# A change to a kernel

A Trainium2 kernel in Tile for eight cores. Each change is traced through the code before it is run; then its result is given, and at the end why.

## The inputs

From the reference program:

~~~python
kernel_name = 'mk_xattn_ffn_d1_seqx_r4_c909bc'
~~~

The reference program's inputs, by name, type and shape, before any split over the cores:

~~~text
x: bfloat16 [8, 256, 512]
ctx_2048: bfloat16 [8, 256, 512]
L0_xattn_Wq: bfloat16 [256, 256]
L0_xattn_bq: bfloat16 [256]
L0_xattn_Wk: bfloat16 [256, 256]
L0_xattn_bk: bfloat16 [256]
L0_xattn_Wv: bfloat16 [256, 256]
L0_xattn_bv: bfloat16 [256]
L0_xattn_Wo: bfloat16 [256, 256]
L0_xattn_bo: bfloat16 [256]
L0_ffn_rms_weight: bfloat16 [512]
L0_ffn_router_w: bfloat16 [512, 8]
L0_ffn_w_gate: bfloat16 [8, 512, 256]
L0_ffn_w_up: bfloat16 [8, 512, 256]
L0_ffn_w_down: bfloat16 [8, 256, 512]
L0_ffn_sw_gate: bfloat16 [512, 256]
L0_ffn_sw_up: bfloat16 [512, 256]
L0_ffn_sw_down: bfloat16 [256, 512]
~~~

## The kernel

This version passes the check below.

~~~python
import contextlib
import concourse.bass as bass
from concourse import mybir
from concourse.masks import make_identity
from concourse.replica_groups import get_hbm_peer
F32 = mybir.dt.float32
BF = mybir.dt.bfloat16
ACT = mybir.ActivationFunctionType
ALU = mybir.AluOpType
PAIR = ("core_a", "core_b")
C, T, E, F = 256, 512, 8, 256
EN = mybir.EngineType
ORDERED = {EN.PE, EN.Activation, EN.DVE, EN.SP, EN.Pool}
SHIFT = 64.0
CHANNEL = 35.75
QMAX, KSUM = 7.0, 80.0
RC_MAX = 1e29
CAP = 64
GROUPS = [list(range(8))]
def input_shard_spec():
    spec = {"x": (PAIR, None, None), "ctx_2048": (PAIR, None, None)}
    for n in ("Wq", "Wk", "Wv", "Wo"):
        spec["L0_xattn_" + n] = ("hbm", None)
    for n in ("bq", "bk", "bv", "bo"):
        spec["L0_xattn_" + n] = ("hbm",)
    return spec
def kernel(tc, ins, outs):
    nc = tc.nc
    out = outs[0]
    with tc.sbuf_pool(name="sb", bufs=1) as sb, tc.psum_pool(name="ps", bufs=1) as ps, tc.manual_schedule(engines=ORDERED):
        tiles = {}
        def sbt(shape, dt, name):
            if name not in tiles:
                tiles[name] = sb.tile(shape, dt, name=name)
            return tiles[name]
        def bank(name, tag="mm", dt=F32, shape=(128, T)):
            return ps.tile(list(shape), dt, name=name, tag=tag, bufs={"s": 3, "av": 1, "mm": 1}[tag])
        stack = contextlib.ExitStack()
        x_sb = [sbt([128, 2, T], BF, f"x_sb{b}") for b in range(2)]
        c_sb = [sbt([128, 2, T], BF, f"c_sb{b}") for b in range(2)]
        xo = sbt([128, 2, T], BF, "xo")
        wn = {k: sbt([128, C], BF, "wn_" + k) for k in "qkvo"}
        brow = sbt([2, C], BF, "brow")
        brow2 = sbt([2, T], BF, "brow2")
        warm = sbt([128, T], BF, "warm")
        nc.vector.memset(warm[:], 0.0)
        nc.vector.memset(brow[:], 0.0)
        ones = sbt([128, 1], BF, "ones")
        nc.gpsimd.memset(ones[:], 1.0)
        nc.vector.memset(brow2[:], 0.0)
        by_head = sbt([128, 128], BF, "by_head")
        nc.vector.memset(by_head[:], 0.0)
        for h in range(4):
            nc.vector.memset(by_head[32 * h : 32 * h + 32, 32 * h : 32 * h + 32], 1.0)
        pm = sbt([128, 2, 2], F32, "pm")
        for j, v in enumerate((1.0 / CHANNEL, -1.0 / CHANNEL, 1e-20, -1e-20)):
            nc.vector.memset(pm[:, j // 2, j % 2 : j % 2 + 1], v)
        def rows(ap):
            return ap.rearrange("(a p) t -> p a t", p=128)
        def load_w(eng, k):
            return eng.dma_start(out=wn[k][:], in_=ins["L0_xattn_W" + k][:, :])
        def row1(n):
            return ins[n][:].rearrange("(o c) -> o c", o=1)
        def behind(d, prior):
            tc.add_manual_dep(d.ins, prior.ins.name, mybir.DependencyInfo(mybir.DependencyClass.Sync, mybir.DependencyReason.DATA), reason="bulk loads behind urgent ones")
        for ct in range(2):
            nc.sync.dma_start(out=x_sb[0][:, ct], in_=ins["x"][0, ct * 128 : ct * 128 + 128, :])
        load_w(nc.sync, "k")
        nc.sync.dma_start(out=c_sb[0][:], in_=rows(ins["ctx_2048"][0]))
        load_w(nc.sync, "q")
        load_w(nc.sync, "v")
        ident = sbt([128, 128], BF, "ident")
        for j, n in enumerate(("L0_xattn_bq", "L0_xattn_bk")):
            nc.gpsimd.dma_start(
                out=brow[j : j + 1, 0:C].rearrange("o (h k) -> o h k", k=32)[:, :, 0:16],
                in_=ins[n][:].rearrange("(o h k) -> o h k", o=1, k=16),
            )
        make_identity(nc, ident[:])
        mhalf = sbt([128, 2], F32, "mhalf")
        nc.gpsimd.memset(mhalf[:], -0.5)
        nc.sync.dma_start(out=x_sb[1][:], in_=rows(ins["x"][1]))
        nc.sync.dma_start(out=c_sb[1][:], in_=rows(ins["ctx_2048"][1]))
        load_w(nc.sync, "o")
        rw = sbt([128, 4, E], BF, "rw")
        wg = sbt([128, 9, 4, F], BF, "wg")
        wu = sbt([128, 9, 4, F], BF, "wu")
        wd = sbt([128, 9, 2, T], BF, "wd")
        nc.sync.dma_start(out=wg[:, 8], in_=rows(ins["L0_ffn_sw_gate"][:, :]))
        nc.sync.dma_start(out=wu[:, 8], in_=rows(ins["L0_ffn_sw_up"][:, :]))
        member = nc.sync.partition_id() % 2
        for b in range(2):
            nc.sync.dma_start(out=xo[:, b], in_=ins["x"][b, bass.ds(member * 128, 128), :])
        nc.sync.dma_start(out=rw[:], in_=rows(ins["L0_ffn_router_w"][:, :]))
        for e0 in range(0, 8, 2):
            for n, t in (("L0_ffn_w_gate", wg), ("L0_ffn_w_up", wu)):
                nc.sync.dma_start(out=t[:, e0 : e0 + 2], in_=ins[n][e0 : e0 + 2].rearrange("e (a p) f -> p e a f", p=128))
        def load_down(prior):
            behind(nc.sync.dma_start(out=wd[:, 8], in_=rows(ins["L0_ffn_sw_down"][:, :])), prior)
            for e0 in range(0, 8, 2):
                nc.sync.dma_start(out=wd[:, e0 : e0 + 2], in_=ins["L0_ffn_w_down"][e0 : e0 + 2].rearrange("e (a p) f -> p e a f", p=128))
        bqk = sbt([128, 2, 2], F32, "bqk")
        bvo = sbt([128, 2], F32, "bvo")
        rmsw = sbt([128, 4], F32, "rmsw")
        v_sb = [sbt([128, 4, 8, 17], BF, f"v_sb{b}") for b in range(2)]
        upto = sbt([128, 128], BF, "upto")
        slots = sbt([128, CAP, E], BF, "slots")
        wcomb = [sbt([128, 128], BF, f"wcomb{b}") for b in range(2)]
        sel = sbt([128, 8, 128], BF, "sel")
        wqT = sbt([128, 2, 2, 4, 32], BF, "wqT")
        wkT = sbt([128, 2, 2, 4, 32], BF, "wkT")
        wvT = sbt([128, 2, 128], BF, "wvT")
        woT = sbt([128, 2, 128], BF, "woT")
        nc.vector.memset(wkT[:, :, :, :, 16:32], 0.0)
        nc.vector.memset(wqT[:, :, :, :, 16:32], 0.0)
        def transpose_w(name, dst, padded, eng, tag):
            pt = bank("wt_ps", tag, BF, (128, 2, 128))
            for ct in range(2):
                nc.tensor.transpose(pt[:, ct], wn[name][:, ct * 128 : ct * 128 + 128], ident[:])
            if padded:
                o = dst[:, :, :, :, 0:16].rearrange("p a g h k -> p a (g h) k")
                i = pt[:].rearrange("p a (gh k) -> p a gh k", k=16)
            else:
                o, i = dst[:], pt[:]
            if eng == "act":
                nc.scalar.copy(out=o, in_=i)
            else:
                nc.vector.tensor_copy(out=o, in_=i)
        xn = x_sb
        ln = {}
        def ln1_stats(b, cts=(0, 1)):
            st = sbt([128, 2, 6], F32, f"st1_{b}")
            mv = sbt([128, 2, 2], F32, f"mv1_{b}")
            ve = sbt([128, 2], F32, f"ve1_{b}")
            r = sbt([128, 2], F32, f"r1_{b}")
            for ct in cts:
                nc.vector.bn_stats(out=st[:, ct], in_=x_sb[b][:, ct])
                nc.vector.bn_aggr(out=mv[:, ct], in_=st[:, ct])
                nc.gpsimd.tensor_scalar(out=ve[:, ct : ct + 1], in0=mv[:, ct, 1:2], scalar1=1e-5, scalar2=None, op0=ALU.add)
                nc.gpsimd.tensor_tensor(out=r[:, ct : ct + 1], in0=ve[:, ct : ct + 1], in1=mhalf[:, 0:1], op=ALU.pow)
            ln[b] = mv, r
        def ln1_apply(b):
            mv, r = ln[b]
            for ct in range(2):
                nc.vector.tensor_scalar(out=xn[b][:, ct], in0=x_sb[b][:, ct], scalar1=mv[:, ct, 0:1], scalar2=r[:, ct : ct + 1], op0=ALU.subtract, op1=ALU.mult)
        qT = [sbt([128, 2, T], BF, f"qT{b}") for b in range(2)]
        kT = [sbt([128, 2, T], BF, f"kT{b}") for b in range(2)]
        pq = {}
        def proj_qk(b, g, j, eng, tag, pre=0):
            src, w = ((xn, wqT), (c_sb, wkT))[j]
            p = pq[b, g, j] = bank("qk_ps", tag)
            for _ in range(pre):
                nc.tensor.matmul(p[:], lhsT=warm[:, 0:128], rhs=warm[:], start=True, stop=True)
            for ct in range(2):
                nc.tensor.matmul(p[:], lhsT=w[:, ct, g].rearrange("p h k -> p (h k)"), rhs=src[b][:, ct], start=ct == 0, stop=ct == 1)
            if eng:
                evac_qk(b, g, j, eng)
        def first_qk(j):
            src, w = ((xn, wqT), (c_sb, wkT))[j]
            p = pq["first", j] = [bank("qk2_ps", tg) for tg in (("s", "s"), ("s", "mm"))[j]]
            for ct in range(2):
                for hf in ((1, 0), (0, 1))[j]:
                    nc.tensor.matmul(p[hf][:, 0:C], lhsT=w[:, ct, 0].rearrange("p h k -> p (h k)"), rhs=src[0][:, ct, hf * C : hf * C + C], start=ct == 0, stop=ct == 1)
        qc = [sbt([128, 2, T], BF, f"qc{b}") for b in range(2)]
        q0 = sbt([128, T], BF, "q0")
        k0 = sbt([128, 128], BF, "k0")
        ka = sbt([128, 128], BF, "ka")
        kmx = sbt([128, 4], F32, "kmx")
        qmx = sbt([128, 4], F32, "qmx")
        k0mx = sbt([128, 1], F32, "k0mx")
        X = mybir.AxisListType.X
        def largest(out_ap, in_ap):
            nc.vector.tensor_reduce(out=out_ap, in_=in_ap, axis=X, op=ALU.max, apply_absolute_value=True)
        def limits(b, g):
            i = 2 * b + g
            largest(kmx[:, i : i + 1], kT[b][:, g])
            lim = sbt([128, 2], F32, f"lim{i}")
            nc.vector.scalar_tensor_tensor(out=lim[:], in0=pm[:, 0], scalar=kmx[:, i : i + 1], in1=pm[:, 1], op0=ALU.mult, op1=ALU.add)
            nc.vector.reciprocal(lim[:], lim[:])
        def hold(b, g):
            lim = sbt([128, 2], F32, f"lim{2 * b + g}")
            nc.vector.tensor_scalar(out=qc[b][:, g], in0=qT[b][:, g], scalar1=lim[:, 0:1], scalar2=lim[:, 1:2], op0=ALU.min, op1=ALU.max)
        def first_k():
            p, bias = pq["first", 1], bqk[:, 1, 0:1]
            nc.scalar.activation(ka[:], p[0][:, 0:128], ACT.Abs, bias=bias)
            nc.scalar.activation(kT[0][:, 0, 0:128], p[0][:, 0:128], ACT.Identity, bias=bias)
        def first_q():
            p, dst, bias = pq["first", 0], qT[0], bqk[:, 0, 0:1]
            bs = bank("bs_ps", "av", F32, (128, 128))
            nc.tensor.matmul(bs[:], lhsT=by_head[:], rhs=ka[:], start=True, stop=True)
            nc.scalar.activation(dst[:, 0, 0:C], p[0][:, 0:C], ACT.Identity, bias=bias)
            nc.vector.tensor_scalar(out=dst[:, 0, C:T], in0=p[1][:, 0:C], scalar1=bias, scalar2=None, op0=ALU.add)
            nc.vector.scalar_tensor_tensor(out=k0[:], in0=bs[:], scalar=KSUM, in1=kT[0][:, 0, 0:128], op0=ALU.is_le, op1=ALU.mult)
            nc.vector.tensor_scalar(out=q0[:], in0=dst[:, 0], scalar1=QMAX, scalar2=-QMAX, op0=ALU.min, op1=ALU.max)
            p, bias = pq["first", 1], bqk[:, 1, 0:1]
            nc.scalar.activation(kT[0][:, 0, 128:C], p[0][:, 128:C], ACT.Identity, bias=bias)
            nc.scalar.activation(kT[0][:, 0, C:T], p[1][:, 0:C], ACT.Identity, bias=bias)
            nc.vector.tensor_reduce(out=k0mx[:], in_=bs[:], axis=X, op=ALU.max)
        def evac_qk(b, g, j, eng):
            p, dst = pq[b, g, j], (qT, kT)[j]
            bias = bqk[:, j, g : g + 1]
            cut = {"act": T, "dve": 0, "both": 264}[eng]
            if cut:
                nc.scalar.activation(dst[b][:, g, 0:cut], p[:, 0:cut], ACT.Identity, bias=bias)
            if cut < T:
                nc.vector.tensor_scalar(out=dst[b][:, g, cut:], in0=p[:, cut:], scalar1=bias, scalar2=None, op0=ALU.add)
        def proj_v(b, tag):
            p = bank("v_ps", tag, F32, (128, 4, 128))
            for st in range(4):
                for ct in range(2):
                    nc.tensor.matmul(p[:, st], lhsT=c_sb[b][:, ct, st * 128 : st * 128 + 128], rhs=wvT[:, ct], start=st == 0 and ct == 0, stop=ct == 1, skip_group_check=True)
            nc.vector.tensor_copy(out=v_sb[b][:, :, :, 0:16], in_=p[:].rearrange("p s (h k) -> p s h k", k=16))
        o_sb = [sbt([128, 4, 8, 16], BF, f"o_sb{b}") for b in range(2)]
        p_sb, a_ps, sc = {}, {}, {}
        rcs = sbt([128, 64 + 6 + 16], F32, "rcs")
        def scores(n):
            b, g, st = n // 8, n // 4 % 2, n % 4
            if st == 0:
                p_sb[b, g] = sb.tile([128, 4, 4, T], BF, name="p_sb", tag="p_sb", bufs=2)
            s2 = [bank("s_ps", "s", F32, (128, 2, T)) for _ in range(2)]
            for h in range(4):
                nc.tensor.matmul(
                    s2[h // 2][:, h % 2],
                    lhsT=(kT[b][32 * h : 32 * h + 32, g, st * 128 : st * 128 + 128] if n else k0[32 * h : 32 * h + 32]),
                    rhs=(qc[b][32 * h : 32 * h + 32, g] if n else q0[32 * h : 32 * h + 32]),
                    start=True,
                    stop=True,
                )
            sc[n] = s2
        def exps(n, units=(0, 1)):
            b, g, st = n // 8, n // 4 % 2, n % 4
            s2 = sc[n]
            for i in units:
                nc.scalar.activation(p_sb[b, g][:, st, 2 * i : 2 * i + 2], s2[i][:], ACT.Exp, bias=-SHIFT, scale=0.25)
        def av(n):
            b, g, st = n // 8, n // 4 % 2, n % 4
            if st == 0:
                a_ps[b, g] = bank("av_ps", "av", F32, (128, 4, 4, 17))
            a = a_ps[b, g]
            for h in range(4):
                for tt in range(4):
                    nc.tensor.matmul(
                        a[:, tt, h],
                        lhsT=p_sb[b, g][:, st, h, tt * 128 : tt * 128 + 128],
                        rhs=v_sb[b][:, st, 4 * g + h],
                        start=st == 0 and h == 0 and tt == 0,
                        stop=st == 3,
                        skip_group_check=True,
                    )
        def o_evac(b, g):
            a = a_ps[b, g]
            i = 16 * (2 * b + g)
            rc = rcs[:, i : i + 16].rearrange("p (a b c) -> p a b c", a=4, c=1)
            nc.vector.tensor_scalar(out=rc, in0=a[:, :, :, 16:17], scalar1=1e-37, scalar2=None, op0=ALU.max)
            nc.vector.reciprocal(rc, rc)
            nc.vector.tensor_tensor(out=o_sb[b][:, :, 4 * g : 4 * g + 4], in0=a[:, :, :, 0:16], in1=rc.to_broadcast([128, 4, 4, 16]), op=ALU.mult)
        oT = [sbt([128, T], BF, f"oT{b}") for b in range(2)]
        peer = [sbt([128, T], BF, f"peer{b}") for b in range(2)]
        gath = {n: sbt([128, 8, w], BF, "g_" + n) for n, w in (("a0", C + 2), ("a1", C), ("b0", C), ("b1", C))}
        links = {}
        def gather(dst, src, slot):
            cc = links["cc"]
            recv = cc.sems[slot]
            cc.remote_dma_broadcast_einops(dst[:], src[:], remote_sem=recv, repeat="R p f -> S p R f")
            cc.wait_inc(recv, 16, acquire=[dst[:]])
        def swap(dst, src, slot):
            cc = links["cc"]
            recv = cc.sems[slot]
            for arm in tc.SwitchCoreId([EN.Pool]):
                to = get_hbm_peer(arm.pa)
                cc.remote_dma(dst[:], src[:], remote_sem=recv, pid=to.peer_pid, routing_id=to.peer_routing_id, dma_engine_mask=to.peer_dma_mask)
            cc.wait_inc(recv, 16, acquire=[dst[:]])
        x1 = [sbt([128, T], F32, f"x1_{b}") for b in range(2)]
        hT = [sbt([128, 4, 128], BF, f"hT{b}") for b in range(2)]
        wbc = []
        def exchange(b, tag, again=False):
            pt = bank("ot_ps", tag, BF, (128, 4, 128))
            for tt in range(4):
                nc.tensor.transpose(pt[:, tt], o_sb[b][:, tt].rearrange("p h k -> p (h k)"), ident[:])
            nc.vector.tensor_scalar(out=oT[b][:], in0=pt[:].rearrange("p a b -> p (a b)"), scalar1=bvo[:, 0:1], scalar2=None, op0=ALU.add)
            if again:
                gather(links["orc"][:, b], oT[b], b)
            else:
                swap(peer[b], oT[b], b)
        zs, rt, wTs = {}, {}, {}
        def mid_y(b, tag, base=None):
            p = bank("y_ps", tag)
            for j in range(2):
                if base is not None:
                    w, o = woT[:, j], links["orc"][:, b, bass.ds(base + j, 1)].rearrange("p o t -> p (o t)")
                else:
                    w, o = woT[:, bass.ds((mine, other)[j], 1)].rearrange("p o t -> p (o t)"), (oT, peer)[j][b][:]
                nc.tensor.matmul(p[:], lhsT=w, rhs=o, start=j == 0, stop=j == 1)
            ev = nc.vector.scalar_tensor_tensor(out=x1[b][:], in0=p[:], scalar=bvo[:, 1:2], in1=xo[:, b], op0=ALU.add, op1=ALU.add)
            return ev
        def y_own(b, tag):
            p = bank("y_ps", tag)
            nc.tensor.matmul(p[:], lhsT=ident[:], rhs=xo[:, b], start=True, stop=False)
            nc.tensor.matmul(p[:], lhsT=woT[:, bass.ds(mine, 1)].rearrange("p o t -> p (o t)"), rhs=oT[b][:], start=False, stop=False)
            return p
        def y_peer(b, p):
            nc.tensor.matmul(p[:], lhsT=woT[:, bass.ds(other, 1)].rearrange("p o t -> p (o t)"), rhs=peer[b][:], start=False, stop=True)
        def mid_bn(b, src=None):
            st = sbt([128, 6], F32, f"st2_{b}")
            mv = sbt([128, 2], F32, f"mv2_{b}")
            nc.vector.bn_stats(out=st[:], in_=x1[b][:] if src is None else src[:])
            if src is not None:
                nc.scalar.activation(x1[b][:], src[:], ACT.Identity, bias=bvo[:, 1:2])
            nc.vector.bn_aggr(out=mv[:], in_=st[:])
            rb = sbt([128, 1], F32, f"rb_{b}")
            ve = sbt([128, 1], F32, f"ve_{b}")
            nc.gpsimd.tensor_scalar(out=ve[:], in0=mv[:, 1:2], scalar1=1.0 + 1e-6, scalar2=1e-11, op0=ALU.mult, op1=ALU.add)
            nc.gpsimd.tensor_tensor(out=rb[:], in0=ve[:], in1=mhalf[:, 0:1], op=ALU.pow)
            zs[b] = mv, rb
        def mid_z(b, src=None):
            mv, rb = zs[b]
            z = sbt([128, T], BF, f"z{b}")
            nc.vector.tensor_scalar(out=z[:], in0=x1[b][:] if src is None else src[:], scalar1=mv[:, 0:1], scalar2=rb[:], op0=ALU.subtract, op1=ALU.mult)
            zs[b] = z
        def mid_h(b, tag):
            z = zs[b]
            pt = bank("ht_ps", tag, BF, (128, 4, 128))
            for dt in range(4):
                nc.tensor.transpose(pt[:, dt], z[:, dt * 128 : dt * 128 + 128], ident[:])
            nc.vector.tensor_tensor(out=hT[b][:], in0=pt[:], in1=rmsw[:].unsqueeze(2).to_broadcast([128, 4, 128]), op=ALU.mult)
        def mid_h2(b, tags):
            pt = [bank("ht_ps", tag, BF, (128, 2, 128)) for tag in tags]
            for dt in range(4):
                nc.tensor.transpose(pt[dt % 2][:, dt // 2], zs[b][:, dt * 128 : dt * 128 + 128], ident[:])
            for dt in (0, 2):
                nc.scalar.activation(hT[b][:, dt], pt[0][:, dt // 2], ACT.Copy, scale=rmsw[:, dt : dt + 1])
            for dt in (1, 3):
                nc.vector.tensor_scalar(out=hT[b][:, dt], in0=pt[1][:, dt // 2], scalar1=rmsw[:, dt : dt + 1], scalar2=None, op0=ALU.mult)
        def mid_router(b, tag, late=False, half=0.5):
            lp = bank("lg_ps", tag, F32, (128, E))
            for dt in range(4):
                nc.tensor.matmul(lp[:], lhsT=hT[b][:, dt], rhs=rw[:, dt], start=dt == 0, stop=dt == 3)
            lg = sbt([128, E], F32, f"lg{b}")
            m8 = sbt([128, 8], F32, f"m8{b}")
            nm = sbt([128, 1], F32, f"nm{b}")
            msk = sbt([128, E], BF, f"msk{b}")
            mskh = sbt([128, E], BF, f"mskh{b}")
            nc.vector.max(out=m8[:], in_=lp[:])
            nc.vector.tensor_copy(out=lg[:], in_=lp[:])
            nc.vector.tensor_scalar(out=msk[:], in0=lg[:], scalar1=m8[:, 1:2], scalar2=None, op0=ALU.is_ge)
            nc.vector.tensor_scalar(out=nm[:], in0=m8[:, 0:1], scalar1=m8[:, 1:2], scalar2=-0.5, op0=ALU.add, op1=ALU.mult)
            nc.vector.tensor_scalar(out=mskh[:], in0=msk[:], scalar1=half, scalar2=None, op0=ALU.mult)
            if not late:
                mid_router1(b)
        def mid_router1(b):
            rt[b] = sbt([128, E], F32, f"rth{b}")
            nc.scalar.activation(rt[b][:], sbt([128, E], F32, f"lg{b}")[:], ACT.Tanh, bias=sbt([128, 1], F32, f"nm{b}")[:])
        def mid_router2(b):
            nc.vector.scalar_tensor_tensor(out=wcomb[b][:, 0:E], in0=rt[b][:], scalar=1.0, in1=sbt([128, E], BF, f"mskh{b}")[:], op0=ALU.add, op1=ALU.mult)
        def mid_w(b, tag):
            wt = bank("wct_ps", tag, BF, (128, 128))
            wT = sbt([128, 128], BF, f"wT{b}")
            nc.tensor.transpose(wt[:], wcomb[b][:], ident[:])
            nc.vector.tensor_copy(out=wT[:], in_=wt[:])
            wTs[b] = wT
        def mid_bc(b, tag):
            wT = wTs[b]
            for e, tg in ((0, tag), (4, "s")):
                p = bank("wb_ps", tg, F32, (128, 4, 128))
                for j in range(4):
                    nc.tensor.matmul(p[:, j], lhsT=sel[:, e + j], rhs=wT[:], start=j == 0, stop=True, skip_group_check=True)
                nc.scalar.copy(out=wbc[b][:, e : e + 4], in_=p[:])
        aT = []
        order = [8, 0, 1, 2, 3, 4, 5, 6, 7]
        def gu_mm(b, es, tag, part=(0, 4), p=None):
            if p is None:
                p = bank("gu_ps", tag, F32, (128, len(es), 4, 128))
            for j, e in enumerate(es):
                for i in range(*part):
                    w = (wg, wu)[i // 2]
                    ft = i % 2
                    for dt in range(4):
                        nc.tensor.matmul(p[:, j, i], lhsT=w[:, e, dt, ft * 128 : ft * 128 + 128], rhs=hT[b][:, dt], start=dt == 0 and i == 0, stop=dt == 3, skip_group_check=True)
            return b, es, p
        def evac_gu(job):
            b, es, p = job
            gv = sb.tile([128, 1, 4, 128], BF, name="gv", tag="gv", bufs=1)
            nc.scalar.copy(out=gv[:], in_=p[:])
            return b, es, gv
        def act(job):
            b, es, p = job[:3]
            k = len(es)
            g = p[:, :, 0:2]
            th = sb.tile([128, 2, 2, 128], BF, name="th", tag="th", bufs=4)[:, 0:k]
            nc.scalar.activation(th, g, ACT.Tanh, scale=0.5)
            gs = g
            if k == 2:
                gs = sb.tile([128, 2, 2, 128], BF, name="gs", tag="gs", bufs=4)[:]
                nc.scalar.copy(out=gs, in_=g)
            return (*job, th, gs)
        def d1(job):
            b, es, p, th, gs = job
            k = len(es)
            t1 = sb.tile([128, k, 2, 128], BF if k == 2 else F32, name="t1", tag="t1%d" % k, bufs=3)[:]
            nc.vector.scalar_tensor_tensor(out=t1, in0=th, scalar=1.0, in1=p[:, :, 2:4], op0=ALU.add, op1=ALU.mult)
            return b, es, gs, t1
        def d2(job, a8=None):
            b, es, gs, t1 = job
            k = len(es)
            if es == [8]:
                nc.vector.scalar_tensor_tensor(out=aT[b][:, 8:9] if a8 is None else a8[b][:], in0=t1, scalar=0.5, in1=gs, op0=ALU.mult, op1=ALU.mult)
                return None
            t2 = sb.tile([128, 2, 2, 128], BF, name="t2", tag="t2", bufs=3)[:, 0:k]
            nc.vector.tensor_tensor(out=t2, in0=t1, in1=gs, op=ALU.mult)
            return b, es, t2
        def d3(job):
            b, es, t2 = job
            k, e0 = len(es), es[0]
            nc.vector.tensor_tensor(out=aT[b][:, e0 : e0 + k], in0=t2, in1=wbc[b][:, e0 : e0 + k].unsqueeze(2).to_broadcast([128, k, 2, 128]), op=ALU.mult)
        ht = [[sbt([128, E * CAP], BF, f"ht{b}{dt}") for dt in range(4)] for b in range(2)]
        ae = [sbt([128, E, 2, CAP], BF, f"ae{b}") for b in range(2)]
        a8 = [sbt([128, 1, 2, 128], BF, f"a8{b}") for b in range(2)]
        pick = [sbt([128, CAP, E], BF, f"pick{b}") for b in range(2)]
        back = [sbt([128, 4, 128], BF, f"back{b}") for b in range(2)]
        ysb = [[sbt([128, T], BF, f"ysb{b}{i}") for i in range(4)] for b in range(2)]
        def route(b, tag):
            msk = sbt([128, E], BF, f"msk{b}")
            pos = sbt([128, E], BF, f"pos{b}")
            pp = bank("pos_ps", tag, F32, (128, E))
            nc.tensor.matmul(pp[:], lhsT=upto[:], rhs=msk[:], start=True, stop=True)
            nc.vector.tensor_tensor(out=pos[:], in0=pp[:], in1=msk[:], op=ALU.mult)
            nc.vector.tensor_tensor(out=pick[b][:], in0=slots[:], in1=pos[:].unsqueeze(1).to_broadcast([128, CAP, E]), op=ALU.is_equal)
        def crowded(b):
            pos = sbt([128, E], BF, f"pos{b}")
            nc.vector.tensor_scalar(out=rcs[:, 70 + 8 * b : 78 + 8 * b], in0=pos[:], scalar1=RC_MAX / (CAP + 1), scalar2=None, op0=ALU.mult)
        def dispatch(b, dts, tag, engs):
            p = bank("dp_ps", tag, F32, (128, len(dts), E * CAP))
            for j, dt in enumerate(dts):
                nc.tensor.matmul(p[:, j], lhsT=zs[b][:, dt * 128 : dt * 128 + 128], rhs=pick[b][:].rearrange("p s e -> p (s e)"), start=True, stop=True)
            for j, dt in enumerate(dts):
                o, i = ht[b][dt][:].rearrange("p (e s) -> p e s", e=E), p[:, j].rearrange("p (s e) -> p e s", e=E)
                if engs[j] == "act":
                    nc.scalar.activation(o, i, ACT.Copy, scale=rmsw[:, dt : dt + 1])
                else:
                    nc.vector.tensor_scalar(out=o, in0=i, scalar1=rmsw[:, dt : dt + 1], scalar2=None, op0=ALU.mult)
        def gs_mm(b, e0, k, js=None, p=None):
            if p is None:
                p = bank("gs_ps", "s", F32, (128, k, 4, CAP))
            for j in range(*(js or (0, k))):
                e = e0 + j
                for i in range(4):
                    w = (wg, wu)[i // 2]
                    ft = i % 2
                    for dt in range(4):
                        nc.tensor.matmul(p[:, j, i], lhsT=w[:, e, dt, ft * 128 : ft * 128 + 128], rhs=ht[b][dt][:, e * CAP : e * CAP + CAP], start=j % 2 == 0 and i == 0 and dt == 0, stop=dt == 3, skip_group_check=True)
            return b, e0, k, p
        def gs_act(job):
            b, e0, k, p = job
            gs = sb.tile([128, 4, 2, CAP], BF, name="gs", tag="gs", bufs=4)[:, 0:k]
            nc.scalar.activation(gs, p[:, :, 0:2], ACT.Silu)
            return b, e0, k, p, gs
        def gs_ae(job):
            b, e0, k, p, gs = job
            nc.vector.tensor_tensor(out=ae[b][:, e0 : e0 + k], in0=gs, in1=p[:, :, 2:4], op=ALU.mult)
        def shared_act(job):
            b, es, p = job
            gs = sb.tile([128, 2, 2, 128], BF, name="gs", tag="gs", bufs=4)[:, 0:1]
            nc.scalar.activation(gs, p[:, :, 0:2], ACT.Silu)
            return b, p, gs
        def shared_ae(job):
            b, p, gs = job
            nc.vector.tensor_tensor(out=a8[b][:], in0=gs, in1=p[:, :, 2:4], op=ALU.mult)
        def back_p(b):
            pw = sb.tile([128, E, CAP], BF, name="pw", tag="pw", bufs=1)
            nc.vector.tensor_tensor(out=pw[:].rearrange("p e s -> p s e"), in0=pick[b][:], in1=wcomb[b][:, 0:E].unsqueeze(1).to_broadcast([128, CAP, E]), op=ALU.mult)
            return pw
        def back_t(b, pw, tag):
            pt = bank("bk_ps", tag, BF, (128, 4, 128))
            for i in range(4):
                nc.tensor.transpose(pt[:, i], pw[:, 2 * i : 2 * i + 2].rearrange("p e s -> p (e s)"), ident[:])
            nc.vector.tensor_copy(out=back[b][:], in_=pt[:])
        def down_mm(b, pairs, p=None):
            if p is None:
                p = bank("yy_ps", "s", F32, (128, 2, T))
            for i in pairs:
                for ft in range(2):
                    for m in range(2):
                        e = 2 * i + m
                        nc.tensor.matmul(p[CAP * m : CAP * m + CAP, i % 2], lhsT=ae[b][:, e, ft], rhs=wd[:, e, ft], start=ft == 0, stop=ft == 1, skip_group_check=True)
            return p
        def down_half(b, i, cs):
            p = bank("yh_ps", "s", F32, (128, cs.stop - cs.start))
            for ft in range(2):
                for m in range(2):
                    e = 2 * i + m
                    nc.tensor.matmul(p[CAP * m : CAP * m + CAP], lhsT=ae[b][:, e, ft], rhs=wd[:, e, ft, cs], start=ft == 0, stop=ft == 1, skip_group_check=True)
            return p
        def down_evac(b, pairs, p, eng):
            for i in pairs:
                if eng == "act":
                    nc.scalar.copy(out=ysb[b][i][:], in_=p[:, i % 2])
                else:
                    nc.vector.tensor_copy(out=ysb[b][i][:], in_=p[:, i % 2])
        def combine_a(parts):
            if 8 in parts:
                dn_ps["a"] = bank("dn_ps", "av")
            dn = dn_ps["a"]
            for i in parts:
                if i == 8:
                    for ft in range(2):
                        nc.tensor.matmul(dn[:], lhsT=a8[0][:, 0, ft], rhs=wd[:, 8, ft], start=ft == 0, stop=False)
                else:
                    nc.tensor.matmul(dn[:], lhsT=back[0][:, i], rhs=ysb[0][i][:], start=False, stop=i == 3)
            if 3 in parts:
                finish(0, slice(0, C), "a0", dn[:, 0:C])
                finish(0, slice(C, T), "a1", dn[:, C:T])
        def combine(b, cs, tag, name, parts):
            w = cs.stop - cs.start
            if 8 in parts:
                dn_ps[name] = bank("dn_ps", tag, F32, (128, w))
            dn = dn_ps[name]
            for i in parts:
                if i == 8:
                    for ft in range(2):
                        nc.tensor.matmul(dn[:], lhsT=a8[b][:, 0, ft], rhs=wd[:, 8, ft, cs], start=ft == 0, stop=False)
                else:
                    nc.tensor.matmul(dn[:], lhsT=back[b][:, i], rhs=ysb[b][i][:, cs], start=False, stop=i == 3)
            if 3 in parts:
                finish(b, cs, name, dn[:])
        def finish(b, cs, name, dn):
            w = cs.stop - cs.start
            o = sbt(list(gath[name].shape[::2]), BF, "o_" + name)
            nc.vector.tensor_tensor(out=o[:, 0:w], in0=dn, in1=x1[b][:, cs], op=ALU.add)
            send(b, gath[name], o, cs, {"a0": 2, "a1": 3, "b0": 4, "b1": 5}[name])
        def send(b, dst, src, cols, slot):
            gather(dst, src, slot)
            o = out.rearrange("(i b) (m p) t -> b m p i t", b=2, p=128)
            for m in range(2):
                nc.sync.dma_start(out=o[b, m][:, :, cols], in_=dst[:, :, 0 : cols.stop - cols.start].rearrange("p (i m) t -> p i m t", m=2)[:, :, m, :])
        dn_ps = {}
        def down(b, cs, tag, name, es=order):
            w = cs.stop - cs.start
            if es[0] == order[0]:
                dn_ps[name] = bank("dn_ps", tag, F32, (128, w))
            dn = dn_ps[name]
            for e in es:
                for ft in range(2):
                    nc.tensor.matmul(dn[:], lhsT=aT[b][:, e, ft], rhs=wd[:, e, ft, cs], start=e == order[0] and ft == 0, stop=e == order[-1] and ft == 1)
            if es[-1] == order[-1]:
                finish(b, cs, name, dn[:])
        def busy(k, tag):
            p = bank("busy_ps", tag)
            for _ in range(k):
                nc.tensor.matmul(p[:], lhsT=warm[:, 0:128], rhs=warm[:], start=True, stop=True)
        mine = nc.tensor.snap(nc.tensor.partition_id() % 2)
        other = nc.tensor.snap(1 - mine)
        busy(4, "av")
        transpose_w("k", wkT, True, "act", "mm")
        ln1_stats(0)
        busy(1, "av")
        pt = bank("b_ps", "mm", BF, (128, 2, 2))
        for i in range(2):
            nc.tensor.transpose(pt[:, i], brow[:, i * 128 : i * 128 + 128], ident[0:2, 0:2])
        nc.vector.tensor_copy(out=bqk[:], in_=pt[:].rearrange("p g j -> p j g"))
        transpose_w("q", wqT, True, "act", "s")
        first_qk(1)
        ln1_apply(0)
        first_k()
        first_qk(0)
        first_q()
        for b in range(2):
            nc.gpsimd.memset(v_sb[b][:, :, :, 16:17], 1.0)
            nc.gpsimd.memset(wcomb[b][:], 0.0)
        nc.gpsimd.dma_start(out=brow2[0:1, 0:128], in_=row1("L0_xattn_bv"))
        nc.gpsimd.dma_start(out=brow2[0:1, 128:C], in_=row1("L0_xattn_bo"))
        nc.gpsimd.dma_start(out=brow2[1:2, :], in_=row1("L0_ffn_rms_weight"))
        nc.gpsimd.memset(upto[:], 1.0)
        nc.gpsimd.affine_select(out=upto[:], in_=upto[:], pattern=[[1, 128]], base=0, channel_multiplier=-1, compare_op=ALU.is_ge, fill=0.0)
        nc.gpsimd.iota(slots[:], pattern=[[1, CAP], [0, E]], base=1, channel_multiplier=0, allow_small_or_imprecise_dtypes=True)
        nc.gpsimd.memset(sel[:], 1.0)
        nc.gpsimd.affine_select(out=sel[:], in_=sel[:], pattern=[[-1, 8], [0, 128]], base=0, channel_multiplier=1, compare_op=ALU.is_equal, fill=0.0)
        def biases2(tag):
            pt = bank("b_ps", tag, BF, (128, 264))
            for ct in range(2):
                nc.tensor.transpose(pt[:, ct * 128 : ct * 128 + 128], wn["o"][:, ct * 128 : ct * 128 + 128], ident[:])
            for i in range(4):
                nc.tensor.transpose(pt[:, 256 + 2 * i : 258 + 2 * i], brow2[:, i * 128 : i * 128 + 128], ident[0:2, 0:2])
            b = pt[:, 256:264].rearrange("p (i j) -> p i j", j=2)
            nc.vector.tensor_copy(out=woT[:], in_=pt[:, 0:256].rearrange("p (a c) -> p a c", a=2))
            nc.vector.tensor_copy(out=bvo[:], in_=b[:, 0:2, 0])
            nc.vector.tensor_copy(out=rmsw[:], in_=b[:, :, 1])
        def fill(n):
            if n == 0:
                limits(0, 0)
                hold(0, 0)
                transpose_w("v", wvT, False, "dve", "av")
                proj_qk(0, 1, 1, "dve", "mm")
            if n == 1:
                proj_v(0, "av")
                limits(0, 1)
            if n == 2:
                proj_qk(0, 1, 0, "dve", "mm", 1)
                hold(0, 1)
                ln1_stats(1, (0,))
            if n in (3, 4, 5):
                g, j = {3: (0, 1), 4: (1, 1), 5: (0, 0)}[n]
                proj_qk(1, g, j, "dve", "mm", n < 5)
            if n == 3:
                ln1_stats(1, (1,))
            if n == 4:
                ln1_apply(1)
            if n == 5:
                limits(1, 0)
            if n == 6:
                hold(1, 0)
                proj_v(1, "mm")
            if n == 7:
                proj_qk(1, 1, 0, "dve", "mm")
            if n in (8, 12):
                if n == 12:
                    busy(1, "mm")
                    mid_h(0, "mm")
                av(n - 1)
                o_evac((n - 1) // 8, (n - 1) // 4 % 2)
            if n == 8:
                biases2("mm")
            if n == 9:
                exchange(0, "av")
                limits(1, 1)
                hold(1, 1)
                busy(3, "mm")
            if n == 10:
                load_down(mid_y(0, "mm"))
                mid_bn(0)
                largest_q(0)
            if n == 11:
                mid_z(0)
                largest_q(1)
                busy(2, "mm")
            if n == 13:
                busy(3, "mm")
                mid_router(0, "mm", True)
                largest_q(2)
            if n == 14:
                route(0, "mm")
                largest_q(3)
            if n == 15:
                busy(2, "mm")
                dispatch(0, (0,), "mm", ("dve",))
                dispatch(0, (2, 3), "s", ("act", "act"))
                dispatch(0, (1,), "s", ("dve",))
        def largest_q(i):
            largest(qmx[:, i : i + 1], qT[i // 2][:, i % 2])
            if i == 0:
                nc.vector.tensor_scalar(out=rcs[:, 64:65], in0=qmx[:, 0:1], scalar1=RC_MAX / QMAX, scalar2=None, op0=ALU.mult)
                nc.vector.tensor_scalar(out=rcs[:, 65:66], in0=k0mx[:], scalar1=RC_MAX / KSUM, scalar2=None, op0=ALU.mult)
            if i == 3:
                nc.vector.scalar_tensor_tensor(out=rcs[:, 66:70], in0=kmx[:], scalar=RC_MAX / CHANNEL, in1=qmx[:], op0=ALU.mult, op1=ALU.mult)
        def unsafe_flag():
            m = sbt([128, 1], F32, "flag")
            nc.vector.tensor_reduce(out=m[:], in_=rcs[:], axis=X, op=ALU.max)
            oa = sbt([128, C + 2], BF, "o_a0")
            nc.vector.tensor_scalar(out=oa[:, C : C + 2], in0=m[:].to_broadcast([128, 2]), scalar1=0.99 * RC_MAX, scalar2=None, op0=ALU.is_gt)
        def any_unsafe():
            fr = sbt([128, 1], BF, "fl_r")
            fi = sbt([1, 1], mybir.dt.int32, "fl_i")
            nc.vector.tensor_reduce(out=fr[:], in_=gath["a0"][:, :, C], axis=mybir.AxisListType.X, op=ALU.max)
            p = bank("fl_ps", "mm", F32, (1, 1))
            nc.tensor.matmul(p[:], lhsT=fr[:], rhs=ones[:], start=True, stop=True)
            nc.vector.tensor_copy(out=fi[:], in_=p[:])
            return nc.values_load(fi[0:1, 0:1], min_val=0, max_val=256)
        def safe_attention(b):
            for g in range(2):
                for h in range(4):
                    for tt in range(4):
                        s = bank("f_s", "s")
                        nc.tensor.matmul(s[:], lhsT=qT[b][32 * h : 32 * h + 32, g, tt * 128 : tt * 128 + 128], rhs=kT[b][32 * h : 32 * h + 32, g], start=True, stop=True)
                        nm = sb.tile([128, 1], F32, name="f_nm", tag="f_nm", bufs=2)
                        nc.vector.tensor_reduce(out=nm[:], in_=s[:], axis=mybir.AxisListType.X, op=ALU.max)
                        nc.vector.tensor_scalar(out=nm[:], in0=nm[:], scalar1=-0.25, scalar2=None, op0=ALU.mult)
                        pr = sb.tile([128, T], BF, name="f_pr", tag="f_pr", bufs=2)
                        nc.scalar.activation(pr[:], s[:], ACT.Exp, bias=nm[:], scale=0.25)
                        pt = bank("f_pt", "s", BF, (128, 4, 128))
                        for st in range(4):
                            nc.tensor.transpose(pt[:, st], pr[:, st * 128 : st * 128 + 128], ident[:])
                        pT = sb.tile([128, 4, 128], BF, name="f_pT", tag="f_pT", bufs=2)
                        nc.vector.tensor_copy(out=pT[:], in_=pt[:])
                        a = bank("f_a", "av", F32, (128, 17))
                        for st in range(4):
                            nc.tensor.matmul(a[:], lhsT=pT[:, st], rhs=v_sb[b][:, st, 4 * g + h], start=st == 0, stop=st == 3)
                        rc = sb.tile([128, 1], F32, name="f_rc", tag="f_rc", bufs=2)
                        nc.vector.reciprocal(rc[:], a[:, 16:17])
                        nc.vector.tensor_scalar(out=o_sb[b][:, tt, 4 * g + h], in0=a[:, 0:16], scalar1=rc[:], scalar2=None, op0=ALU.mult)
        def again():
            spare = [sb.tile([128, 4, 4, T], BF, name="p_sb", tag="p_sb", bufs=2)[:].rearrange("p a b t -> p (a b t)") for _ in range(2)]
            links["orc"] = spare[0].rearrange("p (b r t) -> p b r t", b=2, r=8)
            aT[:] = [spare[1][:, 0:2304].rearrange("p (e f t) -> p e f t", e=9, f=2)] * 2
            wbc[:] = [spare[1][:, 2304:3328].rearrange("p (e t) -> p e t", e=8)] * 2
            with tc.collective(replica_groups=GROUPS, shared_outs=[links["orc"], *(t[:] for t in gath.values())], sems=6) as cc:
                links["cc"] = cc
                for b in range(2):
                    safe_attention(b)
                    exchange(b, "mm", True)
                    mid_y(b, "mm", nc.tensor.snap((nc.tensor.partition_id() // 2) * 2))
                    mid_bn(b)
                    mid_z(b)
                    mid_h(b, "mm")
                    mid_router(b, "mm", half=0.25)
                    mid_router2(b)
                    mid_w(b, "mm")
                    mid_bc(b, "mm")
                    d2(d1(act(gu_mm(b, [8], "s"))))
                    for e in range(0, 8, 2):
                        d3(d2(d1(act(gu_mm(b, [e, e + 1], "s")))))
                    if b == 0:
                        down(0, slice(0, C), "av", "a0")
                        down(0, slice(C, T), "mm", "a1")
                    else:
                        down(1, slice(0, C), "av", "b0")
                        down(1, slice(C, T), "mm", "b1")
        G = {}
        links["cc"] = stack.enter_context(tc.collective(replica_groups=GROUPS, shared_outs=[t[:] for t in (*peer, *gath.values())], sems=6))
        for n in range(16):
            if n % 4 == 3:
                av(n - 2)
            scores(n)
            if n > 1 and n % 4 in (0, 2):
                av(n - 2)
            exps(n)
            fill(n)
            if n == 4:
                av(n - 1)
                o_evac(0, 0)
        av(14)
        mid_router1(0)
        av(15)
        o_evac(1, 1)
        G[8] = shared_act(gu_mm(0, [8], "mm"))
        mid_router2(0)
        exchange(1, "av")
        P0 = gs_mm(0, 0, 4, (0, 2))
        y1 = y_own(1, "av")
        gs_mm(0, 0, 4, (2, 3), P0[3])
        shared_ae(G[8])
        pw = back_p(0)
        crowded(0)
        y_peer(1, y1)
        gs_mm(0, 0, 4, (3, 4), P0[3])
        mid_bn(1, y1)
        P0 = gs_act(P0)
        P1 = gs_act(gs_mm(0, 4, 2))
        gs_ae(P0)
        back_t(0, pw, "mm")
        mid_z(1, y1)
        P2 = gs_act(gs_mm(0, 6, 2))
        mid_h2(1, ("av", "mm"))
        gs_ae(P1)
        gs_ae(P2)
        Y0 = down_mm(0, (0,))
        mid_router(1, "mm")
        down_mm(0, (1,), Y0)
        down_evac(0, (0, 1), Y0, "act")
        G[8] = gu_mm(1, [8], "s", (0, 3))
        route(1, "mm")
        G[8] = evac_gu(gu_mm(1, [8], "s", (3, 4), G[8][2]))
        combine_a([8])
        dispatch(1, (0,), "s", ("act",))
        dispatch(1, (1,), "mm", ("dve",))
        dispatch(1, (2,), "s", ("act",))
        dispatch(1, (3,), "s", ("dve",))
        Y1 = down_mm(0, (2, 3))
        down_evac(0, (2, 3), Y1, "act")
        crowded(1)
        unsafe_flag()
        mid_router2(1)
        pw = back_p(1)
        P0 = gs_mm(1, 0, 4, (0, 2))
        combine_a([0, 1])
        combine_a([2, 3])
        gs_mm(1, 0, 4, (2, 4), P0[3])
        G[8] = shared_act(G[8])
        shared_ae(G[8])
        back_t(1, pw, "mm")
        P0 = gs_act(P0)
        P1 = gs_act(gs_mm(1, 4, 2))
        P2 = gs_act(gs_mm(1, 6, 2))
        gs_ae(P0)
        gs_ae(P1)
        gs_ae(P2)
        Y = [down_mm(1, (0,)), down_mm(1, (1,)), down_mm(1, (2,))]
        down_evac(1, (0,), Y[0], "act")
        down_evac(1, (1,), Y[1], "dve")
        down_evac(1, (2,), Y[2], "act")
        H = down_half(1, 3, slice(0, C))
        nc.vector.tensor_copy(out=ysb[1][3][:, 0:C], in_=H[:])
        combine(1, slice(0, C), "av", "b0", [8, 0, 1, 2])
        combine(1, slice(0, C), "av", "b0", [3])
        H = down_half(1, 3, slice(C, T))
        nc.scalar.copy(out=ysb[1][3][:, C:T], in_=H[:])
        combine(1, slice(C, T), "mm", "b1", [8, 0, 1, 2, 3])
        stack.close()
        with tc.If(any_unsafe() > 0):
            again()
~~~

## The check

Each version is built for the chip and then run in the instruction-level simulator with its race detector on. The run must end, and the outputs must be finite and agree with the reference within bounds. A version can fail by a data race, a semaphore race, a deadlock, NaN or inf, wrong values, a read of memory that it has not written, or a refusal by the build. The simulator fills memory that was never written with NaN and refuses most reads of bytes that still belong to an earlier tile. Tile gives a tile its slot at its first write; tiles of one tag take their slots in the order in which the code first writes them, while other ready work may be reordered; a deadlock over slots is found when the kernel is built.

## Change 1, to the kernel above

~~~diff
--- before.py
+++ after.py
@@ -303,8 +303,6 @@
             st = sbt([128, 6], F32, f"st2_{b}")
             mv = sbt([128, 2], F32, f"mv2_{b}")
             nc.vector.bn_stats(out=st[:], in_=x1[b][:] if src is None else src[:])
-            if src is not None:
-                nc.scalar.activation(x1[b][:], src[:], ACT.Identity, bias=bvo[:, 1:2])
             nc.vector.bn_aggr(out=mv[:], in_=st[:])
             rb = sbt([128, 1], F32, f"rb_{b}")
             ve = sbt([128, 1], F32, f"ve_{b}")
@@ -322,14 +320,6 @@
             for dt in range(4):
                 nc.tensor.transpose(pt[:, dt], z[:, dt * 128 : dt * 128 + 128], ident[:])
             nc.vector.tensor_tensor(out=hT[b][:], in0=pt[:], in1=rmsw[:].unsqueeze(2).to_broadcast([128, 4, 128]), op=ALU.mult)
-        def mid_h2(b, tags):
-            pt = [bank("ht_ps", tag, BF, (128, 2, 128)) for tag in tags]
-            for dt in range(4):
-                nc.tensor.transpose(pt[dt % 2][:, dt // 2], zs[b][:, dt * 128 : dt * 128 + 128], ident[:])
-            for dt in (0, 2):
-                nc.scalar.activation(hT[b][:, dt], pt[0][:, dt // 2], ACT.Copy, scale=rmsw[:, dt : dt + 1])
-            for dt in (1, 3):
-                nc.vector.tensor_scalar(out=hT[b][:, dt], in0=pt[1][:, dt // 2], scalar1=rmsw[:, dt : dt + 1], scalar2=None, op0=ALU.mult)
         def mid_router(b, tag, late=False, half=0.5):
             lp = bank("lg_ps", tag, F32, (128, E))
             for dt in range(4):
@@ -734,28 +724,29 @@
         exchange(1, "av")
         P0 = gs_mm(0, 0, 4, (0, 2))
         y1 = y_own(1, "av")
-        gs_mm(0, 0, 4, (2, 3), P0[3])
+        y_peer(1, y1)
         shared_ae(G[8])
         pw = back_p(0)
         crowded(0)
-        y_peer(1, y1)
-        gs_mm(0, 0, 4, (3, 4), P0[3])
+        gs_mm(0, 0, 4, (2, 4), P0[3])
         mid_bn(1, y1)
         P0 = gs_act(P0)
         P1 = gs_act(gs_mm(0, 4, 2))
+        mid_z(1, y1)
+        nc.scalar.activation(x1[1][:], y1[:], ACT.Identity, bias=bvo[:, 1:2])
+        P2 = gs_mm(0, 6, 2)
+        mid_h(1, "mm")
+        P2 = gs_act(P2)
         gs_ae(P0)
-        back_t(0, pw, "mm")
-        mid_z(1, y1)
-        P2 = gs_act(gs_mm(0, 6, 2))
-        mid_h2(1, ("av", "mm"))
         gs_ae(P1)
-        gs_ae(P2)
         Y0 = down_mm(0, (0,))
         mid_router(1, "mm")
         down_mm(0, (1,), Y0)
         down_evac(0, (0, 1), Y0, "act")
+        gs_ae(P2)
         G[8] = gu_mm(1, [8], "s", (0, 3))
         route(1, "mm")
+        back_t(0, pw, "av")
         G[8] = evac_gu(gu_mm(1, [8], "s", (3, 4), G[8][2]))
         combine_a([8])
         dispatch(1, (0,), "s", ("act",))
~~~

### Trace

**1. The diff, hunk by hunk.**
- Hunk 1: `mid_bn` loses its ScalarE write of `x1[b]` from `src`. It touches `x1[1]` and the `y_ps` bank (tag "av").
- Hunk 2: `mid_h2` is deleted. It used two `ht_ps` tiles, tags "av" and "mm".
- Hunk 3, start: `y_peer(1, y1)` comes directly after `y_own`. The two later pieces of `P0` become one, `(2, 4)`.
- Hunk 3, middle: `mid_z(1, y1)` moves ahead of the `P2` matmuls. The `x1[1]` activation is written inline after it. `mid_h(1, "mm")` replaces `mid_h2`, and `gs_act(P2)` follows it.
- Hunk 3, end: `gs_ae(P2)` moves behind `down_evac`. `back_t(0, pw, ...)` moves behind `route(1, "mm")` and changes from tag "mm" to "av".

**2. Hunk 1: is `x1[1]` still written before it is read?**
The first reader on the main path is `finish(1, ...)`, with `in1=x1[b][:, cs]`, reached from `combine(1, ..., [3])` near the end. The writer is now `nc.scalar.activation(x1[1][:], y1[:], ACT.Identity, bias=bvo[:, 1:2])`, which covers all 512 columns with the operands of the removed line. In `again()`, `mid_bn(b)` has `src` None and `mid_y` writes `x1`, so the removed branch never ran there. `mid_bn(0)` also has `src` None. Every reader keeps a writer.

**3. Hunk 2: names and the values of `hT[1]`.**
The only call of `mid_h2` was the one replaced. `mid_h` reads `zs[b]`, which `mid_z` sets to the tile `z1` beforehand, and writes all four blocks of `hT[1]`. `rmsw.unsqueeze(2)` broadcasts column `dt` over 128 tokens, so each block gets the factor that `rmsw[:, dt:dt+1]` gave. The VectorE instruction has one PSUM input (`pt`) and one SBUF input, so the limit of one PSUM tensor input that the Trainium skill's PSUM page gives is kept. The bf16 tile holds 4*128*2 = 1024 bytes, within one bank, and each transpose output has 128 unit-step elements starting on a multiple of 256 bytes, so its two-slot words are aligned pairs.

**4. Hunk 3: accumulation in `y1` and `P0`.**
`y_own` issues identity with `start=True`, then own with `start=False`; `y_peer` adds with `start=False, stop=True`. Nothing else is written to that bank in between.
`P0` has shape (128, 4, 4, 64) fp32, 4096 bytes, two banks; each `j` takes 1024 bytes. The first call does j = 0, 1 in bank 0. The call `(2, 4)` starts with j = 2, where `j % 2 == 0` gives a start and clears bank 1. j = 3 has no start, finds its bits clear at its own columns and overwrites, then accumulates over dt. The result is that of the old split.

**5. Can PE, stopped early at `y_peer`, block its own input?**
`y_peer` needs `peer[1]`, filled by the swap in `exchange(1, "av")`. The swap needs `oT[1]`, which needs the `o_sb[1]` transposes on PE and a VectorE evacuation, all issued before `y_own`. The peer core runs the same order and its send needs no work behind its own `y_peer`. No cycle arises; PE may only idle longer.

**6. Tag "av", one slot.**
First writes run `ot_ps`, `y_ps`, `bk_ps`, `dn_ps`. `ot_ps` is released by the VectorE `oT` evacuation.
Readers of `y1` are `bn_stats`, `mid_z` and the inline activation, all coded before `back_t`. That activation stands on ScalarE behind `gs_act(P0)` and `gs_act(P1)`, which need PE only up to `gs_mm(0, 4, 2)`. PE has issued those before its `bk_ps` transposes.
`combine_a([8])` then needs `bk_ps` free, through `tensor_copy(out=back[b][:], in_=pt[:])`. On VectorE that copy follows `gs_ae(P2)` and the two `route(1)` operations, whose matmul is ahead of `back_t` on PE. The slot moves along.

**7. Tag "mm", one slot.**
First writes run `gu_ps` (shared expert, b = 0), `ht_ps`, `lg_ps`, `pos_ps`, `dp_ps`. `gu_ps` is released by `shared_act` and `shared_ae(G[8])`; the latter precedes `bn_stats` on VectorE. `ht_ps` is released by the `hT` multiply, `lg_ps` by `max` and `tensor_copy`, `pos_ps` by the `pos` multiply. Each reader is coded before the next first write.

**8. Tag "s", three slots of two banks.**
The order is scores 15a, 15b, dispatch (2, 3), dispatch (1), P0, P1, P2, Y0, G8, dp0, dp2, dp3, Y1. Counted as a rotation, which is the stricter case, each tile needs the one three places earlier released.
- P1 needs dispatch (2, 3), read by ScalarE in `fill(15)`. P2 needs dispatch (1), read by VectorE there.
- Y0 needs P0: `gs_ae(P0)` is before it. G8 needs P1: `gs_ae(P1)` is before it.
- dp0 needs P2: is the delayed `gs_ae(P2)` still in time? It stands before `gu_mm(1, [8], ...)`, and dp0 comes after `combine_a([8])`. VectorE reaches it after the router operations, which need only `mid_router` matmuls already issued.
- dp2 needs Y0, freed by `down_evac`; dp3 needs G8, freed by `evac_gu`; Y1 needs dp0, freed by its ScalarE evacuation.

The peak of three holds at every point.

**9. Cross-engine cycle through `mid_h`.**
PE transposes `z1` after the P2 matmuls. VectorE produces `z1` from `y1` and from `rb` on Pool, which needs `mv2_1`. VectorE before that waits for `shared_act` only. ScalarE's inline activation needs `y1` and no later PE work; `gs_act(P2)` needs PE matmuls ahead of the transposes. `gs_ae(P0)` behind the `hT` multiply delays Y0 alone. `mid_router1(1)`, the tanh, waits for VectorE `nm`, and `down_evac` follows it; nothing that VectorE needs for `nm` stands behind it. The graph is acyclic.

**10. Remaining data order.**
`down_mm(0, (0,))` and `(1,)` read experts 0 to 3, written by `gs_ae(P0)`. Experts 6 and 7, written by `gs_ae(P2)`, are first read by `down_mm(0, (2, 3))`. `back[0]` is first read by `combine_a([0, 1])`, after `back_t`. `pw` has one slot; `back_p(1)` is coded after `back_t(0)` has read it. The "gs" tag holds four 1024-byte tiles: shared, P0, P1, P2. The next, `shared_act` for b = 1, comes after their readers.
The VectorE and ScalarE reads of `y1` are in one bank; Tile serializes engine pairs on a bank, which answers the collision rule the Trainium skill's PSUM page gives.

**11. Weighing.**
The riskiest new access is `bk_ps` taking the single "av" slot between `y1` and `dn_ps`. It is closed by the inline `x1[1]` activation standing before `back_t(0, pw, "av")`, and by the `back` copy standing before the accumulator's first write. No fault emerged, and the values remain as in the earlier order. The forecast is that the version will pass.

Verdict before the run: it passes the check (chance of passing: 92 in 100).

### Result

The version passed the check.

## Why change 1 passed

A near version deadlocked:

~~~text
concourse.bass_interp.DeadlockException: Deadlock detected!
Tile y_ps_1980 (needed by I-1981, InstMatmult from kernel.py::297) is waiting for a slot of tag 'mm' of pool 'ps' (bufs=1); all of that tag's slots are held by gu_ps_1407.
If the tiles on a line above must be live at the same time, raise bufs= for their tag or give some of them another tag.
Core 0, ins I-1982, InstMatmult from kernel.py::298 deadlocked waiting for instruction I-1981, InstMatmult from kernel.py::297 to start in instruction I-1982
Core 0, ins I-1983, InstMatmult from kernel.py::301 deadlocked waiting for instruction I-1982, InstMatmult from kernel.py::298 to start in instruction I-1983
[cut]
~~~

From that version to this one:

~~~diff
--- before.py
+++ after.py
@@ -724,6 +724,7 @@
         exchange(1, "av")
         P0 = gs_mm(0, 0, 4, (0, 2))
-        y1 = y_own(1, "mm")
+        y1 = y_own(1, "av")
         y_peer(1, y1)
+        shared_ae(G[8])
         pw = back_p(0)
         crowded(0)
@@ -732,9 +733,8 @@
         P0 = gs_act(P0)
         P1 = gs_act(gs_mm(0, 4, 2))
-        shared_ae(G[8])
         mid_z(1, y1)
         nc.scalar.activation(x1[1][:], y1[:], ACT.Identity, bias=bvo[:, 1:2])
         P2 = gs_mm(0, 6, 2)
-        mid_h(1, "av")
+        mid_h(1, "mm")
         P2 = gs_act(P2)
         gs_ae(P0)
~~~

The place most likely to break was the bank in which `y1` is accumulated. `y1 = y_own(1, "av")` takes the one "av" slot after `ot_ps`, and VectorE frees that slot with the `oT` evacuation, which is coded before `bn_stats` and needs only transposes that PE has already issued. The shared expert's `gu_ps` sits in the one "mm" slot. Its last reader, `shared_ae(G[8])`, now stands before `mid_bn(1, y1)` on VectorE, so `mid_h(1, "mm")` finds the slot free.

The near version wrote `y_own(1, "mm")` and placed `shared_ae(G[8])` behind `mid_bn(1, y1)`. `y_ps` then needed `gu_ps` released, the release needed `shared_ae`, `shared_ae` stood behind `bn_stats` on the ordered VectorE queue, and `bn_stats` needed `y1`. The message names the first link: `y_ps_1980`, needed by I-1981, waits for tag 'mm', "held by gu_ps_1407". I-1982 and I-1983 queue behind it. The VectorE link is not printed; it is read from the code order.

The deciding rule is from code and message: with `bufs=1`, the old tile's last reader must not stand behind a consumer of the new tile on an ordered engine. Either edit alone would likely break this cycle (not run).

On a chip. No chip run of this version is shown, and a pass in the simulator leaves that open.

The trace in hindsight. The forecast was right. Steps 6 and 7 decided it: `ot_ps` is released by the `oT` evacuation, and `shared_ae(G[8])` "precedes `bn_stats` on VectorE".

Step 9 is false twice, harmlessly. "VectorE before that waits for `shared_act` only": `mid_router2(0)` also waits for the tanh of `mid_router1(0)`, the `oT` evacuation for PE transposes, and `bn_stats` for `y_peer`. "delays Y0 alone": `gs_ae(P1)` and the VectorE reads in `mid_router(1, "mm")` stand behind `gs_ae(P0)` too. Step 1 is false once, also harmlessly: "`mid_z(1, y1)` moves ahead of the `P2` matmuls". It already stood ahead of them; the change moves it ahead of `gs_ae(P0)` and of `back_t`.

Recounted and right: 4096 bytes for `P0`, 1024 per `j`, four "gs" tiles. The pass settles the slot orders of steps 6 to 8 for the build.

To carry over. When a change moves an accumulator to another single-slot PSUM tag or moves the reader that frees one, check that the old tile's last reader is coded, on its ordered engine, before the first instruction that needs the new tile's result.
